# A change to a kernel

A Trainium2 kernel in raw Bass. Each change is traced through the code before it is run; then its result is given, and at the end why.

## The inputs

The reference program's inputs, by name, type and shape:

~~~text
x: float32 [16, 64, 256]
ctx_2048: float32 [16, 64, 256]
mask_BxSxS2_ff0: float32 [16, 64, 64]
g_xattn: float32 [2]
g_ffn: float32 [2]
L0_xattn_Wq: float32 [256, 256]
L0_xattn_bq: float32 [256]
L0_xattn_Wk: float32 [256, 256]
L0_xattn_bk: float32 [256]
L0_xattn_Wv: float32 [256, 256]
L0_xattn_bv: float32 [256]
L0_ffn_w_gate: float32 [1024, 256]
L0_ffn_w_up: float32 [1024, 256]
L0_ffn_w_down: float32 [256, 1024]
L0_ffn_ln_weight: float32 [1024]
L1_xattn_ln_w: float32 [256]
L1_xattn_ln_b: float32 [256]
L1_xattn_wq: float32 [2048, 256]
L1_xattn_wq_scale: float32 []
L1_xattn_q_in_scale: float32 [256]
L1_xattn_wqx: float32 [2048, 256]
L1_xattn_wqx_scale: float32 []
L1_xattn_qx_in_scale: float32 [256]
L1_xattn_wk: float32 [1024, 256]
L1_xattn_wk_scale: float32 []
L1_xattn_k_in_scale: float32 [256]
L1_xattn_wv: float32 [1024, 256]
L1_xattn_wv_scale: float32 []
L1_xattn_v_in_scale: float32 [256]
L1_xattn_w_kv_x: float32 [2048, 256]
L1_xattn_qln_w: float32 [128]
L1_xattn_qln_b: float32 [128]
L1_xattn_kln_w: float32 [128]
L1_xattn_kln_b: float32 [128]
L1_xattn_qxln_w: float32 [128]
L1_xattn_qxln_b: float32 [128]
L1_xattn_kxln_w: float32 [128]
L1_xattn_kxln_b: float32 [128]
L1_xattn_wproj: float32 [256, 4096]
L1_xattn_proj_w_scale: float32 []
L1_xattn_proj_in_scale: float32 []
L1_xattn_proj_smooth: float32 [4096]
L1_ffn_W1: float32 [7, 256, 256]
L1_ffn_Wg: float32 [7, 256, 256]
L1_ffn_W2: float32 [7, 256, 256]
L1_ffn_Ws1: float32 [256, 256]
L1_ffn_Wsg: float32 [256, 256]
L1_ffn_Ws2: float32 [256, 256]
L1_ffn_gate_w: float32 [256, 7]
L1_ffn_gate_b: float32 [7]
L1_ffn_biases: float32 [7]
~~~

## The kernel

This version passes the check below. Parts that the changes do not touch are left out, as marked.

~~~python
from contextlib import ExitStack, contextmanager
import concourse.bass as bass
from concourse import mybir
F32 = mybir.dt.float32
F32R = mybir.dt.float32r
BF16 = mybir.dt.bfloat16
U16 = mybir.dt.uint16
ALU = mybir.AluOpType
ACT = mybir.ActivationFunctionType
AX = mybir.AxisListType
P = 128
BATCH, SEQ, E = 16, 64, 256
# ... lines 13 to 21 left out
FP8_MAX = 448.0
FP8_NORMAL = 2.0 ** -6
FP8_LIFT = 24.0
# ... lines 25 to 67 left out
class Slots:
    CH = 512
# ... lines 70 to 78 left out
class PassWeights:
    CH = 512
# ... lines 81 to 117 left out
        V = self.nc.vector
# ... lines 119 to 128 left out
        V, s = self.nc.vector, self.sums[:, n, :]
# ... lines 130 to 154 left out
class OutputWeights:
    CH = 512
# ... lines 157 to 171 left out
class Experts:
    NE, X, N = EXPERTS + 1, EXPERTS, ST * P
    MATS = ("L1_W1", "L1_Wg", "L1_W2")
    RING, SETS = 4, 3
    UNITS = [(0, 0), (1, 0), (2, 0), (0, 1), (1, 1), (2, 1)] + [(e, s) for e in range(3, EXPERTS + 1) for s in range(GROUPS)]
    def __init__(self, nc, c, take, k, slots, qkT_at, banks, outputs):
# ... lines 178 to 182 left out
        KB, N, X, NE = 1024, self.N, self.X, self.NE
# ... lines 184 to 244 left out
        V, q, u = self.nc.vector, self.q, j % 2
# ... lines 246 to 299 left out
    def less_max(self, dve, s):
        V, q, r = self.nc.vector, self.q, slice(s * ST, (s + 1) * ST)
# ... lines 302 to 305 left out
    def exponent(self, act, s):
        r = slice(s * ST, (s + 1) * ST)
        act.wait_ge(self.q["sub_done"], s + 1)
        self.nc.scalar.activation(self.lg[:, r, :], self.lg[:, r, :], ACT.Exp).then_inc(self.q["exp_done"], 1)
    def route(self, dve, s):
        V, q, X, r = self.nc.vector, self.q, self.X, slice(s * ST, (s + 1) * ST)
# ... lines 312 to 357 left out
    def product(self, n, f, m):
        e, s = self.UNITS[n]
        w_hi, w_lo, N, dst = self.w_hi[e % self.SETS][m], self.w_lo[e % self.SETS][m], self.N, self.first[f][m]
        for c_ in range(KT):
            at = (slice(None), c_, slice(f * P, (f + 1) * P))
# ... lines 363 to 424 left out
        V, u = self.nc.vector, n % 2
# ... lines 426 to 443 left out
class Ternary:
    def __init__(self, nc, c, take, k, values, raw, wsum):
# ... lines 446 to 452 left out
        self.clipped, self.rounded = take("tern_clipped"), take("tern_rounded")
# ... lines 454 to 472 left out
    def clip(self, dve, n):
        V = self.nc.vector
        dve.wait_ge(self.scaled, n + 1)
        V.tensor_scalar(self.values[n][:], self.raw[n][:], MAGIC, 1.0, ALU.subtract, ALU.min).then_inc(self.clipped, 1)
        dve.wait_ge(self.clipped, n + 1)
        V.tensor_scalar(self.values[n][:], self.values[n][:], -1.0, None, ALU.max).then_inc(self.rounded, 1)
def front(nc, t, k, weights, slots):
    with phase_semaphores(nc) as take, ExitStack() as c:
        FC = INNER // P
        N = ST * P
# ... lines 483 to 488 left out
        KB = 1024
# ... lines 490 to 518 left out
        CH, KC = 512, 2 * KV * D // 512
# ... lines 520 to 526 left out
        RING = 8
        yb, kb = over("yb", [P, RING, N], at["h"], BF16), over("kb", [P, 2, N], at["h"] + 8 * KB, BF16)
# ... lines 529 to 542 left out
        names = ("consts_made", "x_loaded0", "x_loaded1", "qk_loaded", "v_loaded", "gate_loaded", "gate_made", "lnw_loaded", "ln_loaded",
# ... lines 544 to 548 left out
                 "ins_done", "qturned", "lnT_done", "over_done", "clipped", "power_done", "lift_done", "big_done",
# ... lines 550 to 645 left out
        def _(dve):
# ... lines 647 to 652 left out
            def less_max(s):
                dve.wait_ge(q["sc_done"], s + 1)
                for b in range(2):
                    rows = slice(b * SEQ, (b + 1) * SEQ)
# ... lines 657 to 663 left out
            def divide(s):
                dve.wait_ge(q["exp_done"], s * 2 + 2)
                for b in range(2):
                    rows = slice(b * SEQ, (b + 1) * SEQ)
# ... lines 668 to 737 left out
            def round_two(u0):
                two = (u0, u0 + 1)
                for u in two:
                    dve.wait_ge(q["over_done"], u + 1)
                    V.tensor_scalar(yb[:, u % RING, :], yb[:, u % RING, :], FP8_MAX, -FP8_MAX, ALU.min, ALU.max).then_inc(q["clipped"], 1)
                for u in two:
                    dve.wait_ge(q["clipped"], u + 1)
                    V.tensor_scalar(kb[:, u % 2, :].bitcast(U16), yb[:, u % RING, :].bitcast(U16), 0x7F80, None, ALU.bitwise_and).then_inc(q["power_done"], 1)
                for u in two:
                    dve.wait_ge(q["power_done"], u + 1)
                    V.tensor_scalar(kb[:, u % 2, :], kb[:, u % 2, :], FP8_NORMAL, FP8_LIFT, ALU.max, ALU.mult).then_inc(q["lift_done"], 1)
                for u in two:
                    dve.wait_ge(q["lift_done"], u + 1)
                    V.tensor_tensor(big[:, u % 2, :], yb[:, u % RING, :], kb[:, u % 2, :], ALU.add).then_inc(q["big_done"], 1)
                for u in two:
                    s, w = u // W, u % W
                    dve.wait_ge(q["big_done"], u + 1)
                    V.tensor_tensor(k["xq"][:, w // KT, w % KT, s * N:(s + 1) * N], big[:, u % 2, :], kb[:, u % 2, :], ALU.subtract)
# ... lines 756 to 785 left out
            tern.clip(dve, 0)
            tern.clip(dve, 1)
# ... lines 788 to 803 left out
            tern.clip(dve, 2)
# ... lines 805 to 850 left out
        def _(act):
# ... lines 852 to 861 left out
            def exponent(s):
                act.wait_ge(q["sub_done"], s + 1)
                for b in range(2):
                    rows = slice(b * SEQ, (b + 1) * SEQ)
# ... lines 866 to 908 left out
            def over_scale(u):
# ... lines 910 to 914 left out
                out = yb[:, u % RING, :] if w < 3 * KT else k["xq"][:, 3, w % KT, s * N:(s + 1) * N]
# ... lines 916 to 1013 left out
        def _(pe):
# ... lines 1015 to 1041 left out
            def scores(s):
# ... lines 1043 to 1045 left out
                for j in range(ST):
                    at = slice(j * P, (j + 1) * P)
# ... lines 1048 to 1216 left out
def grouped_attention(nc, t, k, slots, own, ctx, own_out, ctx_out):
    with phase_semaphores(nc) as take, ExitStack() as c:
# ... lines 1219 to 1222 left out
        CH = 512
        NN, NV, NP = 6, 2, 4
        NORMS = 4
        LAST = 2 * TILES - 1
# ... lines 1227 to 1238 left out
        yb, kb = (sb(name, [P, 2, 2 * CH], BF16) for name in ("yb", "kb"))
# ... lines 1240 to 1258 left out
        names = ("eps_made", "xqc_done", "qkv_done", "turned", "sc_done", "pt_done", "pv_done", "yh_done", "sq_done", "tev_done",
                 "vev_done", "exp_done", "ptev_done", "qn_done", "kn_done", "max_done", "sub_done", "sum_done", "rec_done",
                 "pn_done", "q1_done", "clipped", "abs_done", "k_done", "big_done", "cat_done", "x_done", "ve_done", "rs_done",
# ... lines 1262 to 1299 left out
        with nc.Block() as block:
            @block.sync
            def _(sp):
# ... lines 1303 to 1364 left out
                moe.store(sp, t, slice(0, ST), (UNITS - 1) * ST)
                moe.store(sp, t, slice(ST, ST + 2), UNITS * ST - 2)
                moe.store(sp, t, slice(ST + 2, TILES), UNITS * ST)
                sp.wait_ge(moe.q["stored"], 16 * 3)
            @block.gpsimd
            def _(pool):
                G = nc.gpsimd
                def copy_tile(n):
# ... lines 1373 to 1380 left out
                    views = slice(3, 4) if cross(n) else slice(0, 3)
# ... lines 1382 to 1388 left out
                def key_rstd(n):
                    heads = slice(n * KV, (n + 1) * KV)
# ... lines 1391 to 1396 left out
                def fp8(n, h):
# ... lines 1398 to 1405 left out
                    G.tensor_tensor(cat[:, h].rearrange("p h (b s) -> p b h s", b=2), yb[:, h, :].rearrange("p (b h s) -> p b h s", b=2, s=SEQ),
                                    kb[:, h, :].rearrange("p (b h s) -> p b h s", b=2, s=SEQ), ALU.subtract).then_inc(q["cat_done"], 1)
# ... lines 1408 to 1445 left out
                        ctx_out.low(pool, 2 * (n - TILES + 1) + 1)
                    normalise(n, 1)
                    if n - 1 in TOKENS:
                        moe.rest(pool, TOKENS[n - 1])
                    rstd(m, 4)
                    if not cross(n):
                        key_rstd(n)
                    rstd(m, 5)
                    fp8(n, 0)
                    fp8(n, 1)
                ahead(0)
                for n in range(LAST):
                    both(n)
                normalise(LAST, 0)
                moe.rest(pool, 4)
                moe.low(pool, 6)
                moe.rstd(pool, 5)
                normalise(LAST, 1)
                moe.hidden_low(pool, 0, 0)
                moe.low(pool, 7)
                moe.low(pool, 8)
                fp8(LAST, 0)
                moe.rest(pool, 5)
                moe.hidden_low(pool, 0, 1)
                fp8(LAST, 1)
                moe.rstd(pool, 6)
                moe.hidden_low(pool, 1, 0)
                moe.hidden_low(pool, 1, 1)
                moe.rest(pool, 6)
                moe.rstd(pool, 7)
                moe.hidden_low(pool, 2, 0)
                moe.rest(pool, 7)
                moe.hidden_low(pool, 2, 1)
                for n in range(3, UNITS):
                    for f in range(KT):
                        moe.hidden_low(pool, n, f)
                    for i in moe.splits_after(n):
                        moe.low(pool, i)
            @block.vector
            def _(dve):
                V = nc.vector
                def sums(n, i):
                    at = measured(n, i)
                    dve.wait_ge(q["sq_done"], at + 1)
                    if at >= NORMS:
                        dve.wait_ge(q["rs_done"], at - NORMS + 1)
                    V.tensor_reduce(ve[:, at % NORMS, :], sq[:, at % 2], AX.X, ALU.add).then_inc(q["ve_done"], 1)
                def key_sums(n):
                    if n == 0:
                        dve.wait_ge(q["eps_made"], 2)
                    dve.wait_ge(q["ksq_done"], n + 1)
                    V.tensor_reduce(kve[:, n * KV:(n + 1) * KV], ksq[:], AX.X, ALU.add).then_inc(q["kve_done"], 1)
                def scale(n, i):
                    at = measured(n, i)
                    dve.wait_ge(q["rs_done"], at + 1)
                    if n > 0 or i >= 2:
                        dve.wait_ge(q["turned"], n * NN + i - 1)
                    V.tensor_tensor(qn[:, i % 2, :].rearrange("p (h d) -> p h d", d=D), bank(n, i)[:].rearrange("p (h d) -> p h d", d=D),
                                    bcast(rs[:, at % NORMS, :], 2, D), ALU.mult).then_inc(q["qn_done"], 1)
                def less_max(n, h):
                    dve.wait_ge(q["sc_done"], n * 2 + h + 1)
                    s3 = sp_[:].rearrange("p (g s) -> p g s", s=SEQ)
                    V.tensor_reduce(mx[:, h, :], s3, AX.X, ALU.max).then_inc(q["max_done"], 1)
                    dve.wait_ge(q["max_done"], n * 2 + h + 1)
                    if n > 0:
                        dve.wait_ge(q["pt_done"], n * 2 + h - 1)
                    V.tensor_tensor(ex[:, h, :].rearrange("p (g s) -> p g s", s=SEQ), s3, bcast(mx[:, h, :], 2, SEQ),
                                    ALU.subtract).then_inc(q["sub_done"], 1)
                def total(n, h):
                    e3 = ex[:, h, :].rearrange("p (g s) -> p g s", s=SEQ)
                    dve.wait_ge(q["exp_done"], n * 2 + h + 1)
                    V.tensor_reduce(sm[:, h, :], e3, AX.X, ALU.add).then_inc(q["sum_done"], 1)
                    dve.wait_ge(q["sum_done"], n * 2 + h + 1)
                    if n > 0:
                        dve.wait_ge(q["pn_done"], n * 2 + h - 1)
                    V.reciprocal(rc[:, h, :], sm[:, h, :]).then_inc(q["rec_done"], 1)
                def unload(n, h):
                    dve.wait_ge(q["pv_done"], n * 2 + h + 1)
                    if n > 0:
                        dve.wait_ge(q["cat_done"], n * 2 + h - 1)
# ... lines 1526 to 1541 stand in the diff
                    done = view + 1 if group else 1
                    V.tensor_scalar(y, y, FP8_MAX, -FP8_MAX, ALU.min, ALU.max).then_inc(q[name + "_clipped"], 1)
                    dve.wait_ge(q[name + "_clipped"], done)
                    V.tensor_scalar(power_.bitcast(U16), y.bitcast(U16), 0x7F80, None, ALU.bitwise_and).then_inc(q[name + "_abs"], 1)
                    dve.wait_ge(q[name + "_abs"], done)
                    V.tensor_scalar(power_, power_, FP8_NORMAL, FP8_LIFT, ALU.max, ALU.mult).then_inc(q[name + "_power"], 1)
                    dve.wait_ge(q[name + "_power"], done)
                    V.tensor_tensor(y, y, power_, ALU.add).then_inc(q[name + "_big"], 1)
                    dve.wait_ge(q[name + "_big"], done)
                    V.tensor_tensor(y, y, power_, ALU.subtract).then_inc(q[name + "_done"], 1)
                def early_tokens():
                    round_tokens(3, 0, "early")
                def late_tokens(view, n=0):
                    if n > 0:
                        dve.wait_ge(q["cat_done"], 2 * n - 1)
                    dve.wait_ge(q["over_done"], KT * (view + 1))
                    if view > 0:
                        dve.wait_ge(q["late_done"], view)
                    else:
                        dve.wait_ge(q["early_done"], 1)
                    round_tokens(view, 1, "late")
                def add_x(n):
                    tile = k["x"][:, n % TILES, :]
                    dve.wait_ge(q["yh_done"], 2 * n + 2)
                    if n >= TILES:
                        dve.wait_ge(q["x_done"], n - TILES + 1)
                    V.scalar_tensor_tensor(tile, proj[OUT_BANK][:, 0:E], weights(n).coef[:, 1:2], tile, ALU.mult, ALU.add).then_inc(q["x_done"], 1)
                def token_moments(j):
                    dve.wait_ge(q["x_done"], TILES + j + 1)
                    moe.moments(dve, j)
                def ahead(n):
                    early_tokens()
                    dve.wait_ge(q["eps_made"], 1)
                    sums(n, 0)
                    own.low(dve, 6, True)
                    sums(n, 1)
                    ctx.mean(dve, 0)
                    scale(n, 1)
                    sums(n, 2)
                    scale(n, 2)
                    sums(n, 3)
                    sums(n, 4)
                    late_tokens(0)
                    own.low(dve, 7, True)
                    scale(n, 4)
                    sums(n, 5)
                    ctx.scale(dve)
                    late_tokens(1)
                    scale(n, 5)
                def both_own(n):
                    m = n + 1
                    less_max(n, 0)
                    sums(m, 0)
                    sums(m, 1)
                    if n == 0:
                        late_tokens(2)
                    total(n, 0)
                    if n % 2 == 0:
                        ctx.low(dve, n // 2)
                    else:
                        ctx.mean(dve, (n + 1) // 2)
                    less_max(n, 1)
                    scale(m, 1)
                    if n > 0:
                        add_x(n - 1)
                    key_sums(n)
                    sums(m, 2)
                    total(n, 1)
                    sums(m, 3)
# ... lines 1611 to 1624 stand in the diff
                    m = n + 1
                    if n - 1 in TOKENS:
                        moe.keep_logits(dve, TOKENS[n - 1], proj[OUT_BANK])
                    less_max(n, 0)
                    if n == TILES - 1:
                        late_tokens(3, n)
                    sums(m, 1)
                    total(n, 0)
                    sums(m, 2)
                    if n in TOKENS:
                        token_moments(TOKENS[n])
                    scale(m, 1)
                    less_max(n, 1)
                    scale(m, 2)
                    if n == TILES - 1:
                        key_sums(n)
                    if n in TOKENS:
                        if n == TILES + 2:
                            dve.wait_ge(q["xqc_done"], TILES)
                        moe.normalise(dve, TOKENS[n])
                    add_x(n - 1)
# ... lines 1646 to 1671 stand in the diff
                total(LAST, 0)
                token_moments(5)
                less_max(LAST, 1)
                total(LAST, 1)
                moe.hidden(dve, 0, 0)
# ... lines 1677 to 1689 stand in the diff
                moe.keep_logits(dve, 5, turns[0])
                moe.hidden(dve, 1, 1)
                moe.route(dve, 0)
                moe.normalise(dve, 6)
                add_x(LAST)
                token_moments(7)
                moe.add(dve, 0)
                moe.hidden(dve, 2, 0)
                moe.keep_logits(dve, 6, turns[0])
                moe.normalise(dve, 7)
                moe.hidden(dve, 2, 1)
                moe.add(dve, 1)
                moe.keep_logits(dve, 7, turns[0])
                moe.less_max(dve, 1)
                moe.hidden(dve, 3, 0)
                moe.hidden(dve, 3, 1)
                moe.add(dve, 2)
                moe.hidden(dve, 4, 0)
                moe.route(dve, 1)
                moe.hidden(dve, 4, 1)
                moe.add(dve, 3)
                for n in range(5, UNITS):
                    moe.hidden(dve, n, 0)
                    moe.hidden(dve, n, 1)
                    moe.add(dve, n - 1)
                moe.add(dve, UNITS - 1)
            @block.scalar
            def _(act):
                A = nc.scalar
                def square(n, i):
                    at = measured(n, i)
                    act.wait_ge(q["qkv_done"], projected(n, i))
                    if at >= 2:
                        act.wait_ge(q["ve_done"], at - 1)
                    A.activation(sq[:, at % 2, :, 0:D], bank(n, i)[:].rearrange("p (h d) -> p h d", d=D), ACT.Square,
                                 scale=D ** -0.5).then_inc(q["sq_done"], 1)
                def keep_context(e):
                    act.wait_ge(q["ctx_done"], e + 1)
                    if e >= 4:
                        act.wait_ge(stored[e % 4], 16)
                    A.activation(late_kept[e % 4], op[:, e % 2], ACT.Copy).then_inc(q["ctx_kept"], 1)
                def key_squares(n):
                    act.wait_ge(q["kn_loaded"], 16 * (n + 1))
                    A.activation(ksq[:, :, 0:D], ksq[:, :, 0:D], ACT.Square, scale=D ** -0.5).then_inc(q["ksq_done"], 1)
                def scale(n, i):
                    half = CHUNKS[i][1]
                    if cross(n):
                        act.wait_ge(q["krs_done"], n - TILES + 1)
                        act.wait_ge(k_loaded[half], 16 * (n - TILES + 1))
                        first = (n - TILES) * KV + 4 * half
                        source, by = kraw[half], krs[:, first:first + 4]
                    else:
                        act.wait_ge(q["rs_done"], measured(n, i) + 1)
                        source, by = bank(n, i), rs[:, measured(n, i) % NORMS, :]
                    if n > 0 or i >= 2:
                        act.wait_ge(q["turned"], n * NN + i - 1)
                    for h in range(4):
                        last = A.activation(qn[:, i % 2, h * D:(h + 1) * D], source[:, h * D:(h + 1) * D], ACT.Copy, scale=by[:, h:h + 1])
                    last.then_inc(q["kn_done"], 1)
                def keep_qk(n, i):
                    act.wait_ge(q["turned"], n * NN + i + 1)
                    kind, at = CHUNKS[i]
                    w, at = (0, 4 * at) if kind == "q" else (2, HEADS + 4 * at)
                    lnp = weights(n).lnp
                    A.activation(qkT[:, n % 2, at:at + 4, :], turns[TURN_BANK[i]][:].rearrange("p (h m) -> p h m", h=4), ACT.Identity,
                                 bias=lnp[:, w + 1:w + 2], scale=lnp[:, w:w + 1]).then_inc(q["tev_done"], 1)
                def keep_v(n, i):
                    if not cross(n):
                        act.wait_ge(q["qkv_done"], projected(n, NN + i))
                        A.activation(v[:, n % 2, i * CH:(i + 1) * CH], bank(n, NN + i)[:], ACT.Copy).then_inc(q["vev_done"], 1)
                def exponent(n, h):
                    act.wait_ge(q["sub_done"], n * 2 + h + 1)
                    A.activation(ex[:, h, :], ex[:, h, :], ACT.Exp, scale=D ** -0.5).then_inc(q["exp_done"], 1)
                def ready_exponent():
                    A.activation(sm[:, 1, 0:1], k["half"][:, 0:1], ACT.Exp)
                def keep_pT(n, h):
                    act.wait_ge(q["pt_done"], n * 2 + h + 1)
                    if n == 0:
                        act.wait_ge(stored[h], 32)
                    A.activation(pT[:, h], turns[PROBS_BANK[h]][:].rearrange("p (g m) -> p g m", g=GH), ACT.Copy).then_inc(q["ptev_done"], 1)
# ... lines 1770 to 1909 left out
            def _(pe):
# ... lines 1911 to 1973 left out
                def scores(n, h):
# ... lines 1975 to 1977 left out
                    for g in range(GH):
                        kv = h * GH + g
                        for b in range(2):
                            rows = slice(b * SEQ, (b + 1) * SEQ)
# ... lines 1982 to 1984 left out
                def turn_p(n, h):
                    pe.wait_ge(q["pn_done"], n * 2 + h + 1)
                    done = 0 if n == LAST else (0, 2)[h]
                    pe.wait_ge(q["tev_done"], n * NN + NN + done)
# ... lines 1989 to 1991 left out
                def attend(n, h):
# ... lines 1993 to 1999 left out
                    if n > 0 or h > 0:
                        pe.wait_ge(q["q1_done"], n * 2 + h)
                    for g in range(GH):
                        kv = h * GH + g
                        for b in range(2):
                            rows = slice(b * SEQ, (b + 1) * SEQ)
# ... lines 2006 to 2128 left out
                pe.wait_ge(q["q1_done"], 2 * LAST + 2)
# ... lines 2130 to 2186 left out
~~~

## The check

Each version is built for the chip and then run in the instruction-level simulator with its race detector on. The run must end, and the outputs must be finite and agree with the reference within bounds. A version can fail by a data race, a semaphore race, a deadlock, NaN or inf, wrong values, a read of memory that it has not written, or a refusal by the build. The simulator fills memory that was never written with NaN and refuses most reads of bytes that still belong to an earlier tile.

## Change 1, to the kernel above

~~~diff
--- before.py
+++ after.py
@@ -1526,16 +1526,16 @@
                     V.tensor_tensor(yb[:, h, :].rearrange("p (b h s) -> p b h s", b=2, s=SEQ),
                                     op[:].rearrange("p b (h s) -> p b h s", s=SEQ),
                                     bcast(bcast(weights(n).ismooth[:, 2 * GH * h:2 * GH * (h + 1)], 1, 2), 3, SEQ), ALU.mult).then_inc(q["q1_done"], 1)
-                def clip(n, h):
-                    dve.wait_ge(q["q1_done"], n * 2 + h + 1)
-                    V.tensor_scalar(yb[:, h, :], yb[:, h, :], FP8_MAX, -FP8_MAX, ALU.min, ALU.max).then_inc(q["clipped"], 1)
-                def power(n, h):
-                    dve.wait_ge(q["clipped"], n * 2 + h + 1)
-                    V.tensor_scalar(kb[:, h, :].bitcast(U16), yb[:, h, :].bitcast(U16), 0x7F80, None, ALU.bitwise_and).then_inc(q["abs_done"], 1)
-                    dve.wait_ge(q["abs_done"], n * 2 + h + 1)
-                    V.tensor_scalar(kb[:, h, :], kb[:, h, :], FP8_NORMAL, FP8_LIFT, ALU.max, ALU.mult).then_inc(q["k_done"], 1)
+                def powers(n, halves=slice(0, 2)):
+                    y, power, done = yb[:, halves, :], kb[:, halves, :], (n + halves.stop if n == LAST else n + 1)
+                    dve.wait_ge(q["q1_done"], n * 2 + halves.stop)
+                    V.tensor_scalar(y, y, FP8_MAX, -FP8_MAX, ALU.min, ALU.max).then_inc(q["clipped"], 1)
+                    dve.wait_ge(q["clipped"], done)
+                    V.tensor_scalar(power.bitcast(U16), y.bitcast(U16), 0x7F80, None, ALU.bitwise_and).then_inc(q["abs_done"], 1)
+                    dve.wait_ge(q["abs_done"], done)
+                    V.tensor_scalar(power, power, FP8_NORMAL, FP8_LIFT, ALU.max, ALU.mult).then_inc(q["k_done"], 1)
                 def lift(n, h):
-                    dve.wait_ge(q["k_done"], n * 2 + h + 1)
+                    dve.wait_ge(q["k_done"], n + h + 1 if n == LAST else n + 1)
                     V.tensor_tensor(yb[:, h, :], yb[:, h, :], kb[:, h, :], ALU.add).then_inc(q["big_done"], 1)
                 def round_tokens(view, group, name):
                     y, power_ = k["xq"][:, view, :, group * ST * P:(group + 1) * ST * P], kb[:, 0, :].rearrange("p (c n) -> p c n", c=KT)
@@ -1611,14 +1611,11 @@
                     scale(m, 2)
                     sums(m, 4)
                     unload(n, 0)
-                    clip(n, 0)
-                    power(n, 0)
                     scale(m, 4)
                     sums(m, 5)
                     unload(n, 1)
-                    clip(n, 1)
                     scale(m, 5)
-                    power(n, 1)
+                    powers(n)
                     lift(n, 0)
                     lift(n, 1)
                 def both_cross(n):
@@ -1646,26 +1643,18 @@
                     total(n, 1)
                     sums(m, 4)
                     unload(n, 0)
-                    clip(n, 0)
                     sums(m, 5)
-                    power(n, 0)
-                    lift(n, 0)
                     scale(m, 4)
                     unload(n, 1)
                     scale(m, 5)
-                    clip(n, 1)
-                    power(n, 1)
+                    powers(n)
+                    lift(n, 0)
                     lift(n, 1)
                 ahead(0)
                 for n in range(TILES - 1):
                     both_own(n)
                 for n in range(TILES - 1, LAST):
                     both_cross(n)
-                def round_fp8(n, h):
-                    unload(n, h)
-                    clip(n, h)
-                    power(n, h)
-                    lift(n, h)
                 less_max(LAST, 0)
                 moe.less_max(dve, 0)
                 moe.keep_logits(dve, 4, proj[OUT_BANK])
@@ -1677,13 +1666,11 @@
                 moe.normalise(dve, 5)
                 add_x(LAST - 1)
                 unload(LAST, 0)
-                clip(LAST, 0)
-                power(LAST, 0)
+                powers(LAST, slice(0, 1))
                 lift(LAST, 0)
                 unload(LAST, 1)
                 moe.hidden(dve, 0, 1)
-                clip(LAST, 1)
-                power(LAST, 1)
+                powers(LAST, slice(1, 2))
                 lift(LAST, 1)
                 moe.hidden(dve, 1, 0)
                 token_moments(6)
~~~

### Trace

**Step 1. The diff, hunk by hunk.**
- Hunk 1a: `clip(n, h)` and `power(n, h)` are replaced by `powers(n, halves)`. It touches `yb`, `kb`, and the semaphores `q1_done`, `clipped`, `abs_done`, `k_done`. For n < LAST one call covers both halves.
- Hunk 1b: `lift` waits for `k_done` at n + 1, or n + h + 1 at LAST.
- Hunk 2, `both_own`: both clips and both powers leave; `powers(n)` stands after `scale(m, 5)`, before the two lifts.
- Hunk 3, `both_cross`: the same, and `lift(n, 0)` moves from before `scale(m, 4)` to after `powers(n)`. The helper `round_fp8` goes.
- Hunk 4, tail: `powers(LAST, slice(0, 1))` and `powers(LAST, slice(1, 2))` take the places of the clip and power pairs.

**Step 2. Names and shapes.** The printed Vector block is complete. Its only calls of the removed functions stand in the diff and are replaced; `round_fp8` has no printed caller. `tern.clip` and `less_max` are other functions. `yb` and `kb` are `[P, 2, 2 * CH]`, that is [128, 2, 1024] bf16. `yb[:, slice(0, 2), :]` is [128, 2, 1024]; `slice(0, 1)` gives [128, 1, 1024]. Partitions stay in dim 0 and the later dims stay within the row. The U16 bitcast keeps the element size at 2 bytes, and `round_tokens` already bitcasts a three-dimensional view. Operands are in SBUF, each instruction has one tensor input, and input and output coincide or are separate buffers. No allocation changes.

**Step 3. Semaphore counts.** TILES is 16·64/128 = 8, since SEQ rows of 16 batches make 1024 rows, if a tile is 128 rows; then LAST = 15. The argument below holds for any LAST.
- n = 0: `clipped`, `abs_done`, `k_done` each go 0 to 1; `done` = 1; both lifts wait for 1.
- n = 7: each goes 7 to 8; `done` = 8; lifts wait for 8.
- n = 14: each goes to 15, and the wait is 15.
- LAST, first half: `done` = 15 + 1 = 16, the sixteenth increment. Second half: `done` = 15 + 2 = 17, the seventeenth.
- `lift(LAST, 0)` waits for 16 and `lift(LAST, 1)` for 17.

Every awaited value is exactly the current total, so no wait is met early or out of reach. Only Vector instructions increment these in the printed lines. `front` takes its own `clipped` within another `phase_semaphores`. Whether `fp8` on GpSimd waits on one of these three names is in lines left out (1398 to 1405); that cannot be told from the print. `big_done` still receives two increments per n, in the order half 0, half 1.

**Step 4. Read after write on the Vector queue.** The Trainium skill, on VectorE perf modes, says that the drain does not make a same-engine read-after-write safe, so every link needs a wait.
- Unload to clip: the clip reads both halves. Its wait is `q1_done` at n·2 + `halves.stop`, which is 2n + 2 for a full call: 2, 16, 30 at n = 0, 7, 14. Both unloads are inside that count. At LAST it is 31 then 32, matching the unload of each half.
- Clip to AND: `clipped` at `done`.
- AND to max and multiply: `abs_done` at `done`.
- Max and multiply to lift: `k_done` as counted. Lift also reads clipped `yb`, already covered by the `clipped` wait earlier on the same queue.

Each link has its own full count.

**Step 5. Could the joint write hit `yb` or `kb` while GpSimd still reads them for n - 1?** The GpSimd reader is `G.tensor_tensor(cat..., yb[:, h, :]..., kb[:, h, :]...)`, incrementing `cat_done`. `unload(n, h)` waits for `cat_done` at 2n + h - 1. For n = 1: 1 and 2; for n = 7: 14 and, for half 0, 13. `powers(n)` follows `unload(n, 1)`, hence `cat_done` ≥ 2n, so both halves of n - 1 have been read. At LAST, `powers` on half 0 follows only the wait for 29, which is the half 0 read of n = 14, and touches only half 0. Half 1 follows the wait for 30. While GpSimd reads half 0 of LAST, the second call names `slice(1, 2)` only. No overlap.

**Step 6. `round_tokens` borrows `kb[:, 0, :]`.** `late_tokens(2)` runs in `both_own(0)` before either unload, and `powers(0)` comes later on the same queue with `q1_done` waits and many Vector instructions between. The first power write also sits behind the wait on `clipped`, whose clip is a later Vector instruction than the borrow's subtract. `late_tokens(3, 7)` waits for `cat_done` at 13, the half 0 read of n = 6, before writing half 0. The lift of n = 6 that read `kb` half 0 is earlier on the same queue, and that GpSimd read presumably waits for it through `big_done`, so the `cat_done` wait covers it too. Nothing in the new order puts `powers` between a borrow's write and its last read.

**Step 7. Does the later `lift(n, 0)` in `both_cross` close a cycle?** GpSimd's `fp8(n, 0)` presumably needs it. Between its old and new place Vector executes `scale(m, 4)`, `unload(n, 1)`, `scale(m, 5)` and the joint power steps.
- `scale(m, 4)` and `scale(m, 5)` need `rs_done`, from `rstd(m, 4)` and `rstd(m, 5)`. GpSimd issues both before `fp8(n, 0)`.
- `unload(n, 1)` needs `pv_done` 2n + 2. TensorE's `attend(n, 1)` needs `q1_done` 2n + 1, supplied by `unload(n, 0)`, which precedes. Its probabilities need `pn_done`, from `normalise(n, 1)`, also ahead of `fp8(n, 0)` on GpSimd.
- `unload(n, 1)` needs `cat_done` 2n, which concerns n - 1.
- The scales need `turned` at m·6 + 3 and m·6 + 4. TensorE's order around the output product is left out. `cat_done` 2n + 2 already came after `scale(m, 5)`, so only a TensorE wait on the half 0 count 2n + 1 ahead of those turns could matter, and no printed line shows one.

In `both_own` the lifts already stood behind `scale(m, 5)`, so the GpSimd feed point hardly moves. In the tail, lift order is unchanged.

**Step 8. Removed waits.** Gone are the per-half `q1_done`, `clipped` and `abs_done` waits. The joint waits are for the later half, thus at least as strong. The values computed are elementwise identical.

**Step 9. Weighing.** No printed line yields a race, an unreachable count or a changed value. The riskiest new access is the joint write of `kb[:, 0:2, :]` against GpSimd's reads for n - 1; `dve.wait_ge(q["cat_done"], n * 2 + h - 1)` in `unload(n, 1)` closes it. The remaining risk is an unseen waiter on the halved counts or on `cat_done` 2n + 1 in the cross phase. The version is expected to pass.

Verdict before the run: it passes the check (chance of passing: 88 in 100).

### Result

The version passed the check. It also gave the right result on a Trainium2 chip.

## Why change 1 passed

A near version failed with a data race:

~~~text
RaceCondition: Single-core race (core 0)
READ(g_yb) without proper synchronization with prior op WRITE(g_yb) which is DVE instruction #732, but this READ is only synchronized with DVE instructions through #731.
Prior Instruction I-3596 : DVE TensorScalarPtr wait:S[g_q1_done]>=31 out=[dt.bfloat16@g_yb_set:[[2048, 128], [1, 1024]]] in=[dt.bfloat16@g_yb_set:[[2048, 128], [1, 1024]], 448, -448] op0=AluOpType.min reverse0=False op1=AluOpType.max reverse1=False apply_transpose=False is_tensor_scalar_addr=False is_scalar_tensor_tensor=False is_tensor_tensor_scan=False negate_second_output=False  update:S[g_clipped]++1
[cut]
~~~

From that version to this one:

~~~diff
--- before.py
+++ after.py
@@ -1528,5 +1528,5 @@
                                     bcast(bcast(weights(n).ismooth[:, 2 * GH * h:2 * GH * (h + 1)], 1, 2), 3, SEQ), ALU.mult).then_inc(q["q1_done"], 1)
                 def powers(n, halves=slice(0, 2)):
-                    y, power, done = yb[:, halves, :], kb[:, halves, :], n + halves.stop - 1 if n == LAST else n + 1
+                    y, power, done = yb[:, halves, :], kb[:, halves, :], (n + halves.stop if n == LAST else n + 1)
                     dve.wait_ge(q["q1_done"], n * 2 + halves.stop)
                     V.tensor_scalar(y, y, FP8_MAX, -FP8_MAX, ALU.min, ALU.max).then_inc(q["clipped"], 1)
~~~

The easiest place to break was the `done` count in `powers` at LAST. There the joint call splits into two single-half calls, so the counters go from one increment per n to two. After n = 14, `clipped` stands at 15. The half 0 clip raises it to 16 and the half 1 clip to 17. `n + halves.stop` gives 15 + 1 = 16 and 15 + 2 = 17, so each wait needs the increment of the clip just before it. The same numbers hold for `abs_done` and `k_done`.

The near version subtracts 1. `clipped` and `abs_done` are then awaited at 15 and 16, values reached before the respective producer. The message names a clip of `g_yb` waiting for `g_q1_done` >= 31, which is 15·2 + 1: the half 0 call at LAST, instruction #732. The unsynchronised READ is covered only through #731. The reader's own line was cut from the message; it is likely the `ALU.bitwise_and` on `y`, whose wait for 15 was already met by n = 14.

The deciding rule is in the skill page on VectorE: program order and the drain do not protect a same-engine read-after-write. The message applies the same rule.

The trace in hindsight. The forecast was right. Step 3 decided it: waits of 16 and 17 at LAST match the sixteenth and seventeenth increments, and step 4 tied each count to a read-after-write link on the Vector queue. LAST = 15, which step 3 derived conditionally, agrees with the message's 31. Step 3 left open the GpSimd `fp8` waits in left-out lines, and step 7 left open the TensorE order and used a "presumably" for what `fp8(n, 0)` needs. The pass settles that neither hides a fault the check finds, and the chip run gave the right result.

To carry over. When per-half Vector calls are merged into one but the last trip stays split, recount each semaphore across that switch and check that every wait equals the total including its own producer, since queue order alone does not protect the next read.
